# Routed expert output stores move from the sync queue to the scalar queue, with a new schedule for the quad loads on the sync queue

A Trainium2 kernel in raw Bass, reviewed for correctness before it was run.

## The reference

~~~python
import numpy as np
import jax
import jax.numpy as jnp
def _softmax(x, axis=-1):
    return jax.nn.softmax(x, axis=axis)
def _gelu(x):
    return jax.nn.gelu(x, approximate=True)
def _silu(x):
    return jax.nn.silu(x)
def _sigmoid(x):
    return jax.nn.sigmoid(x)
def _layernorm(x, axis=-1, eps=1e-05):
    m = jnp.mean(x, axis=axis, keepdims=True)
    v = jnp.var(x, axis=axis, keepdims=True)
    return (x - m) / jnp.sqrt(v + eps)
def _scatter_add(tgt, idx, src, axis=0):
    return tgt.at[idx].add(src)
def _segment_sum(src, seg, n):
    return jax.ops.segment_sum(src, seg, n)
kernel_name = 'mk_macaron_d1_jaxref_r4_f7536b'
def setup_inputs(seed: int=0):
    np.random.seed(seed)
    _w = jnp.asarray
    def _L0_attn_setup():
        import jax, jax.numpy as jnp
        import numpy as np
        D_MODEL = 256
        D_STATE = 64
        D_HEAD = 64
        N_HEADS = 16
        D_INNER = D_HEAD * N_HEADS
        K = 4
        BATCH = 4
        SEQ = 1024
        LN_EPS = 1e-05
        def _ssd_scan(xh, Bm, Cm, A_param):
            A_disc = jnp.exp(-jnp.exp(A_param))
            def step(h, inp):
                x_t, B_t, C_t = inp
                h = h * A_disc + B_t[:, None, None, :] * x_t[..., None]
                y_t = jnp.einsum('bhdn,bn->bhd', h, C_t)
                return (h, y_t)
            b = xh.shape[0]
            h0 = jnp.zeros((b, N_HEADS, D_HEAD, D_STATE), xh.dtype)
            xs = (jnp.swapaxes(xh, 0, 1), jnp.swapaxes(Bm, 0, 1), jnp.swapaxes(Cm, 0, 1))
            _, ys = jax.lax.scan(step, h0, xs)
            return jnp.swapaxes(ys, 0, 1)
        key = jax.random.key(seed)
        k0, k1, k2, k3, k4 = jax.random.split(key, 5)
        x = jax.random.normal(k0, (BATCH, SEQ, D_MODEL), jnp.float32)
        in_proj_w = jax.random.normal(k1, (2 * D_INNER + 2 * D_STATE, D_MODEL), jnp.float32) / np.sqrt(D_MODEL).astype(np.float32)
        conv_w = jax.random.normal(k2, (D_INNER, 1, K), jnp.float32) * 0.5
        conv_b = jax.random.normal(k3, (D_INNER,), jnp.float32) * 0.1
        A_param = jnp.broadcast_to(-jnp.log(jnp.arange(1, D_STATE + 1, dtype=jnp.float32))[None, None, :], (N_HEADS, D_HEAD, D_STATE))
        ln_w = jnp.ones((D_INNER,), jnp.float32)
        ln_b = jnp.zeros((D_INNER,), jnp.float32)
        out_proj_w = jax.random.normal(k4, (D_MODEL, D_INNER), jnp.float32) / np.sqrt(D_INNER).astype(np.float32)
        return {'x': x, 'in_proj_w': in_proj_w, 'conv_w': conv_w, 'conv_b': conv_b, 'A_param': A_param, 'ln_w': ln_w, 'ln_b': ln_b, 'out_proj_w': out_proj_w}
    _L0_attn_in = _L0_attn_setup()
    def _L0_ffn_setup():
        import jax, jax.numpy as jnp
        import numpy as np
        B, S, H = (1, 512, 256)
        E, K = (16, 4)
        G, TG = (4, 2)
        I_MOE = 128
        N_SH = 2
        SCALE = 2.5
        def _mlp(x, gw, uw, dw):
            return jax.nn.silu(x @ gw.T) * (x @ uw.T) @ dw.T
        def _route(x2d, router_weight, e_bias):
            T = x2d.shape[0]
            scores = jax.nn.sigmoid(x2d @ router_weight.T)
            sc = scores + e_bias[None, :]
            group_scores = jnp.sum(jax.lax.top_k(sc.reshape(T, G, E // G), 2)[0], axis=-1)
            _, gidx = jax.lax.top_k(group_scores, TG)
            gmask = jnp.zeros((T, G), sc.dtype).at[jnp.arange(T)[:, None], gidx].set(1.0)
            smask = jnp.repeat(gmask, E // G, axis=1)
            masked = jnp.where(smask > 0, sc, 0.0)
            _, tidx = jax.lax.top_k(masked, K)
            tw = jnp.take_along_axis(scores, tidx, axis=1)
            tw = tw / (jnp.sum(tw, axis=-1, keepdims=True) + 1e-20)
            tw = tw * SCALE
            return (tidx, tw)
        def _moe_forward(hidden_states, router_weight, e_bias, gate_w, up_w, down_w, sh_gate_w, sh_up_w, sh_down_w):
            orig_shape = hidden_states.shape
            x = hidden_states.reshape(-1, H)
            T = x.shape[0]
            tidx, tw = _route(x, router_weight, e_bias)
            g = jnp.einsum('th,eih->tei', x, gate_w)
            u = jnp.einsum('th,eih->tei', x, up_w)
            h = jax.nn.silu(g) * u
            yo = jnp.einsum('tei,ehi->teh', h, down_w)
            combine = jnp.zeros((T, E), tw.dtype).at[jnp.arange(T)[:, None], tidx].add(tw)
            routed = jnp.einsum('te,teh->th', combine, yo)
            shared = _mlp(hidden_states.reshape(-1, H), sh_gate_w, sh_up_w, sh_down_w)
            return (routed + shared).reshape(orig_shape)
        key = jax.random.key(seed)
        ks = jax.random.split(key, 9)
        s = 0.02
        return {'hidden_states': jax.random.normal(ks[0], (B, S, H), jnp.float32), 'router_weight': jax.random.normal(ks[1], (E, H), jnp.float32) * s, 'e_bias': jnp.zeros((E,), jnp.float32), 'gate_w': jax.random.normal(ks[2], (E, I_MOE, H), jnp.float32) * s, 'up_w': jax.random.normal(ks[3], (E, I_MOE, H), jnp.float32) * s, 'down_w': jax.random.normal(ks[4], (E, H, I_MOE), jnp.float32) * s, 'sh_gate_w': jax.random.normal(ks[5], (N_SH * I_MOE, H), jnp.float32) * s, 'sh_up_w': jax.random.normal(ks[6], (N_SH * I_MOE, H), jnp.float32) * s, 'sh_down_w': jax.random.normal(ks[7], (H, N_SH * I_MOE), jnp.float32) * s}
    _L0_ffn_in = _L0_ffn_setup()
    _d = {'L0_attn_x': _L0_attn_in['x'], 'L0_attn_in_proj_w': _L0_attn_in['in_proj_w'], 'L0_attn_conv_w': _L0_attn_in['conv_w'], 'L0_attn_conv_b': _L0_attn_in['conv_b'], 'L0_attn_A_param': _L0_attn_in['A_param'], 'L0_attn_ln_w': _L0_attn_in['ln_w'], 'L0_attn_ln_b': _L0_attn_in['ln_b'], 'L0_attn_out_proj_w': _L0_attn_in['out_proj_w'], 'L0_ffn_router_weight': _L0_ffn_in['router_weight'], 'L0_ffn_e_bias': _L0_ffn_in['e_bias'], 'L0_ffn_gate_w': _L0_ffn_in['gate_w'], 'L0_ffn_up_w': _L0_ffn_in['up_w'], 'L0_ffn_down_w': _L0_ffn_in['down_w'], 'L0_ffn_sh_gate_w': _L0_ffn_in['sh_gate_w'], 'L0_ffn_sh_up_w': _L0_ffn_in['sh_up_w'], 'L0_ffn_sh_down_w': _L0_ffn_in['sh_down_w']}
    _x0 = _d['L0_attn_x']
    _d['L0_attn_x'] = jax.random.normal(jax.random.fold_in(jax.random.key(seed), 1), (4, 1024, 256), dtype=_x0.dtype)
    del _x0
    return _d
def reference(L0_attn_x, L0_attn_in_proj_w, L0_attn_conv_w, L0_attn_conv_b, L0_attn_A_param, L0_attn_ln_w, L0_attn_ln_b, L0_attn_out_proj_w, L0_ffn_router_weight, L0_ffn_e_bias, L0_ffn_gate_w, L0_ffn_up_w, L0_ffn_down_w, L0_ffn_sh_gate_w, L0_ffn_sh_up_w, L0_ffn_sh_down_w):
    def _L0_attn_ref(x, in_proj_w, conv_w, conv_b, A_param, ln_w, ln_b, out_proj_w):
        import jax, jax.numpy as jnp
        import numpy as np
        D_MODEL = 256
        D_STATE = 64
        D_HEAD = 64
        N_HEADS = 16
        D_INNER = D_HEAD * N_HEADS
        K = 4
        BATCH = 4
        SEQ = 1024
        LN_EPS = 1e-05
        def _ssd_scan(xh, Bm, Cm, A_param):
            A_disc = jnp.exp(-jnp.exp(A_param))
            def step(h, inp):
                x_t, B_t, C_t = inp
                h = h * A_disc + B_t[:, None, None, :] * x_t[..., None]
                y_t = jnp.einsum('bhdn,bn->bhd', h, C_t)
                return (h, y_t)
            b = xh.shape[0]
            h0 = jnp.zeros((b, N_HEADS, D_HEAD, D_STATE), xh.dtype)
            xs = (jnp.swapaxes(xh, 0, 1), jnp.swapaxes(Bm, 0, 1), jnp.swapaxes(Cm, 0, 1))
            _, ys = jax.lax.scan(step, h0, xs)
            return jnp.swapaxes(ys, 0, 1)
        b, L, _ = x.shape
        xBC = x @ in_proj_w.T
        xc = xBC[..., :D_INNER]
        z = xBC[..., D_INNER:2 * D_INNER]
        Bm = xBC[..., 2 * D_INNER:2 * D_INNER + D_STATE]
        Cm = xBC[..., 2 * D_INNER + D_STATE:]
        xt = jnp.swapaxes(xc, 1, 2)
        y = jax.lax.conv_general_dilated(xt, conv_w, window_strides=(1,), padding=[(K - 1, 0)], feature_group_count=D_INNER, dimension_numbers=('NCH', 'OIH', 'NCH'))
        xc = jnp.swapaxes(y + conv_b[None, :, None], 1, 2)
        xc = jax.nn.silu(xc)
        xh = xc.reshape(b, L, N_HEADS, D_HEAD)
        yssd = _ssd_scan(xh, Bm, Cm, A_param).reshape(b, L, D_INNER)
        yg = yssd * jax.nn.silu(z)
        mu = yg.mean(-1, keepdims=True)
        var = yg.var(-1, keepdims=True)
        yn = (yg - mu) / jnp.sqrt(var + LN_EPS) * ln_w + ln_b
        return yn @ out_proj_w.T
    def _L0_ffn_ref(hidden_states, router_weight, e_bias, gate_w, up_w, down_w, sh_gate_w, sh_up_w, sh_down_w):
        import jax, jax.numpy as jnp
        import numpy as np
        B, S, H = (1, 512, 256)
        E, K = (16, 4)
        G, TG = (4, 2)
        I_MOE = 128
        N_SH = 2
        SCALE = 2.5
        def _mlp(x, gw, uw, dw):
            return jax.nn.silu(x @ gw.T) * (x @ uw.T) @ dw.T
        def _route(x2d, router_weight, e_bias):
            T = x2d.shape[0]
            scores = jax.nn.sigmoid(x2d @ router_weight.T)
            sc = scores + e_bias[None, :]
            group_scores = jnp.sum(jax.lax.top_k(sc.reshape(T, G, E // G), 2)[0], axis=-1)
            _, gidx = jax.lax.top_k(group_scores, TG)
            gmask = jnp.zeros((T, G), sc.dtype).at[jnp.arange(T)[:, None], gidx].set(1.0)
            smask = jnp.repeat(gmask, E // G, axis=1)
            masked = jnp.where(smask > 0, sc, 0.0)
            _, tidx = jax.lax.top_k(masked, K)
            tw = jnp.take_along_axis(scores, tidx, axis=1)
            tw = tw / (jnp.sum(tw, axis=-1, keepdims=True) + 1e-20)
            tw = tw * SCALE
            return (tidx, tw)
        def _moe_forward(hidden_states, router_weight, e_bias, gate_w, up_w, down_w, sh_gate_w, sh_up_w, sh_down_w):
            orig_shape = hidden_states.shape
            x = hidden_states.reshape(-1, H)
            T = x.shape[0]
            tidx, tw = _route(x, router_weight, e_bias)
            g = jnp.einsum('th,eih->tei', x, gate_w)
            u = jnp.einsum('th,eih->tei', x, up_w)
            h = jax.nn.silu(g) * u
            yo = jnp.einsum('tei,ehi->teh', h, down_w)
            combine = jnp.zeros((T, E), tw.dtype).at[jnp.arange(T)[:, None], tidx].add(tw)
            routed = jnp.einsum('te,teh->th', combine, yo)
            shared = _mlp(hidden_states.reshape(-1, H), sh_gate_w, sh_up_w, sh_down_w)
            return (routed + shared).reshape(orig_shape)
        return _moe_forward(hidden_states, router_weight, e_bias, gate_w, up_w, down_w, sh_gate_w, sh_up_w, sh_down_w)
    x = L0_attn_x
    x = x + 0.5 * _L0_ffn_ref(_layernorm(x, axis=-1), L0_ffn_router_weight, L0_ffn_e_bias, L0_ffn_gate_w, L0_ffn_up_w, L0_ffn_down_w, L0_ffn_sh_gate_w, L0_ffn_sh_up_w, L0_ffn_sh_down_w)
    x = x + _L0_attn_ref(_layernorm(x, axis=-1), L0_attn_in_proj_w, L0_attn_conv_w, L0_attn_conv_b, L0_attn_A_param, L0_attn_ln_w, L0_attn_ln_b, L0_attn_out_proj_w)
    x = x + 0.5 * _L0_ffn_ref(_layernorm(x, axis=-1), L0_ffn_router_weight, L0_ffn_e_bias, L0_ffn_gate_w, L0_ffn_up_w, L0_ffn_down_w, L0_ffn_sh_gate_w, L0_ffn_sh_up_w, L0_ffn_sh_down_w)
    return x
_drawn_inputs = setup_inputs
def setup_inputs(seed=0):
    import zlib
    import numpy as np
    out = dict(_drawn_inputs(seed))
    spreads = {'L0_attn_ln_w': (1.0, 0.2), 'L0_attn_ln_b': (0.0, 0.1), 'L0_ffn_e_bias': (0.0, 0.52)}
    factors = {'L0_ffn_router_weight': 8.0,
     'L0_ffn_gate_w': 4.041,
     'L0_ffn_up_w': 4.003,
     'L0_ffn_down_w': 4.011,
     'L0_ffn_sh_gate_w': 3.55,
     'L0_ffn_sh_up_w': 3.536,
     'L0_ffn_sh_down_w': 3.525}
    for name, (base, spread) in spreads.items():
        noise = np.random.default_rng([zlib.crc32(name.encode()), seed]).standard_normal(out[name].shape)
        drawn = base * np.exp(spread * noise) if base else spread * noise
        out[name] = jnp.asarray(drawn.astype(out[name].dtype))
    for name, factor in factors.items():
        out[name] = (out[name] * factor).astype(out[name].dtype)
    return out
~~~

## The kernel before

This version passed the check below.

Parts that the change does not touch are left out, as marked.

~~~python
from contextlib import ExitStack
from dataclasses import dataclass, field
import math
import concourse.bass as bass
from concourse import mybir
P = 128
D = 256
KT = D // P
TOK = 4096
TILE = 512
SUB = TILE // P
NT = TOK // TILE
E = 16
SH = 2
NU = SH + E
GROUPS = 4
EPG = E // GROUPS
NB = TOK // P
GT = (3, 3, 2)
NG = len(GT)
TILE0 = [sum(GT[0:g]) for g in range(NG)]
GB = [SUB * n for n in GT]
GMAX = max(GB)
NP = NB // 2
PAIR0 = [2 * t for t in TILE0]
PAD = E * (P - 1)
BLOCKS = [sum(GB[0:g + 1]) for g in range(NG)]
TILES = -(-((4 * TOK + PAD + (E - 4) * (P - 1)) // P) // 4) * 4
READY = [(4 * P * n - PAD) // P // 4 * 4 for n in BLOCKS[0:-1]] + [TILES]
USED = [-(-((4 * P * n + PAD) // P) // 4) * 4 for n in BLOCKS[0:-1]] + [TILES]
TILE_AT = [0] + READY[0:-1]
RP = [(b - a) // 2 for a, b in zip(TILE_AT, READY)]
XQ = 4
YO = 4
GBUF = 4
RESTS = 6 * NB
PIECES_W = [(0, SH), (SH, SH + 6), (SH + 6, SH + 11), (SH + 11, NU)]
FIRST_NORMALIZE = {("route", 5): 3, ("both", 6): 4, ("both", 8): 5, ("shared", 2): 6, ("shared", 3): 7}
SECOND_NORMALIZE = {("route", 1): 2, ("shared", 2): 3, ("both", 6): 4, ("both", 8): 5, ("route", 10): 6, ("shared", 4): 7}
HEAD = 7
START = HEAD - 1
AHEAD = 2
TURN_H = 2
DOWN_ROUTED = 4
DOWN_SHARED = 3
COMBINE = 4
DIRECT = 3
PER = 6
WORDS = [(2 * n + PER - 1) // PER for n in RP]
LOGITS = ((0, 0), (1, 0), (0, 2 * P))
ROUND = 12582912.0
SENTINEL = -3.0e38
TAKEN = -2.0e38
LN_EPS = 1e-5
DI = 1024
CT = DI // P
NST = 64
HALF = P // 2
TAPS = 4
BATCH = 4
PAIRS = DI // 2
COL_Z, COL_BC, COL_CB = DI, 2 * DI, 2 * DI + P
NCOL = 2 * DI + 2 * P
MAX_RATE = 1.25
# ... lines 65 to 68 left out
ALU = mybir.AluOpType
ACT = mybir.ActivationFunctionType
AX = mybir.AxisListType
# ... lines 72 to 82 left out
    for r in range(0, 6):
        yield "route", r
    for r in range(0, 2 if fresh else 4):
        yield "shared", r
    for r in range(6, 10):
        yield "both", r
    for r in range(10, 12):
        yield "route", r
    if fresh:
        for r in range(2, 4):
            yield "shared", r
    else:
        yield "shared", 4
    for r in range(12, 16):
        yield "route", r
    if fresh:
        yield "shared", 4
    yield "shared", 5
    if fresh:
        for r in (10, 11):
            yield "shared", r
    for g in range(NG):
        for i in range(RP[g]):
            yield "routed", (g, i)
        if g == 0 and not fresh:
            for r in (10, 11):
                yield "shared", r
    for r in (12, 13, 14, 15):
        yield "shared", r
UNITS_OF = {"route": 0, "both": SH, "shared": SH, "routed": 1}
@dataclass
class Slot:
    event: int
    first: bool
    last: bool
    unit: int | None = None
    turns: list = field(default_factory=list)
    turn_h: int | None = None
    down: int | None = None
class Slots:
    def __init__(self, events):
        self.events = events
        self.slots, self.first, self.of_unit, self.units, self.of_output = [], {}, [], [], []
        outputs = [(kind, n) for kind, n in events if kind != "route"]
        for k in range(START, len(events)):
            kind, n = events[k]
            self.first[k] = len(self.slots)
            for u in range(max(1, UNITS_OF[kind])):
                slot = Slot(k, u == 0, u + 1 >= UNITS_OF[kind])
                if UNITS_OF[kind]:
                    slot.unit = len(self.units)
                    self.units.append((kind, n, u))
                    self.of_unit.append(len(self.slots))
                self.slots.append(slot)
        self.count = len(self.slots)
        for k in range(START + 1, len(events)):
            self.slots[self.turned_in(k)].turns.append(k)
        done = [s for s in self.slots if s.unit is not None and s.last]
        for yy, slot in enumerate(done):
            routed = self.units[slot.unit][0] == "routed"
            if routed:
                self.slots[self.of_unit[slot.unit] + TURN_H].turn_h = slot.unit
            at = self.of_unit[slot.unit] + (DOWN_ROUTED if routed else DOWN_SHARED)
            if at >= self.count:
                at = len(self.slots)
                self.slots.append(Slot(len(events), False, False))
            self.slots[at].down = yy
            self.of_output.append(slot.unit)
    def turned_in(self, k):
        return max(self.first[k] - AHEAD, 0)
    def routed_before(self, j):
        return sum(kind == "routed" for kind, _, _ in self.units[0:j])
    def of_pair(self, n):
        return [self.of_unit[j] for j, (kind, _, _) in enumerate(self.units) if kind == "routed"][n]
    def combine(self, g, b):
        return self.of_pair(USED[g] // 2 - 1) + DOWN_ROUTED + COMBINE + 8 * b // 5
    def stored_ahead_of(self, g, b):
        late = [n for n in range(sum(RP)) if self.of_pair(n) + DOWN_ROUTED >= self.combine(g, b) + 1]
        return late[0] if late else sum(RP)
class Places:
    def __init__(self, nc, label, base):
        self.nc, self.label, self.end, self.of = nc, label, base, {}
    def put(self, name, shape, dt=F32, at=None):
        start = self.end if at is None else at
        size = (math.prod(shape[1:]) * 4 + 31) // 32 * 32
        if at is None:
            self.end += size
        self.of[name] = start
        return self.nc.alloc_sbuf_tensor_at(f"{self.label}_{name}", shape, dt, offset=start)
def ffn_stage(nc, whole, consts, label, base, banks, src, dst, scratch, w, shared_sems, nth, spots=None):
    ident, upper, ones_m = consts["ident"], consts["upper"], consts["ones"]
    places = Places(nc, label, base)
    def sb(name, shape, dt=F32):
        return places.put(name, shape, dt, spots and spots[name])
    def sem(name):
        if name not in shared_sems:
            shared_sems[name] = whole.enter_context(nc.semaphore(f"ffn_{name}"))
        return shared_sems[name]
    def sems(name, n):
        return [sem(f"{name}{i}") for i in range(n)]
    xT_ps, gu_ps, hT_ps, y_ps = banks
    fresh = nth == 0
    xT_bank = [xT_ps[:, 0], xT_ps[:, 1]] if fresh else [hT_ps[:, 0], xT_ps[:, 1]]
    hT_bank = [hT_ps[:, 0], hT_ps[:, 1]] if fresh else [hT_ps[:, 1], xT_ps[:, 0]]
    LAST = tuple(("shared", r) for r in (12, 13, 14, 15))
    EVENTS = list(ffn_events(fresh))
    OUTPUTS = [(kind, n) for kind, n in EVENTS if kind != "route"]
    def turned(k):
        return xT_bank[k % 2 if fresh or k >= HEAD else 0]
    wgu = sb("wgu", [P, E, KT, 2 * P])
    wd = sb("wd", [P, E, D])
    xq = sb("xq", [P, XQ, SUB, D])
    yo = sb("yo", [P, YO, TILE])
    xn = sb("xn", [P, NB, D])
    xin = sb("xin", [P, NT, SUB, D])
    gbuf = sb("gbuf", [P, GBUF, 4, D])
    xT = sb("xT", [P, 2, TILE])
    sg = sb("sg", [P, 2, 2 * P])
    h = sb("h", [P, 2, 2 * P])
    hT = sb("hT", [P, 4, 2 * P])
    wgu_sh = sb("wgu_sh", [P, SH, KT, 2 * P])
    wd_sh = sb("wd_sh", [P, SH, D])
    blank = gbuf[:, 0]
    score_of = [sb("score0", [P, GMAX * E]), sb("score1", [P, GMAX * E])]
    sc_of = sb("sc", [P, GMAX * E])
    pmax_of = sb("pmax", [P, GMAX * GROUPS * 2])
    pmin_of = sb("pmin", [P, GMAX * GROUPS * 2])
    top1_of = sb("top1", [P, GMAX * GROUPS])
    mid1_of = sb("mid1", [P, GMAX * GROUPS])
    mid2_of = sb("mid2", [P, GMAX * GROUPS])
    gsum_of = sb("gsum", [P, GMAX * GROUPS])
    grank_of = sb("grank", [P, GMAX * GROUPS])
    beats_of = sb("beats", [P, GMAX * GROUPS])
    gmask_of = sb("gmask", [P, GMAX * GROUPS], U32)
    seek_of = sb("seek", [P, GMAX * (E + 4)])
    found_of = sb("found", [P, GMAX * (E + 4)])
    top8_of = sb("top8", [P, GMAX * 8])
    mask_of = sb("mask", [P, GMAX * E])
    wt_of = sb("wt", [P, GMAX * E])
    tsum_of = sb("tsum", [P, GMAX])
    counts_of = sb("counts", [P, 2 * GMAX * E])
    tot_of = sb("tot", [P, GMAX * E])
    run_of = sb("run", [P, GMAX * E])
    s8_of = sb("s8", [P, GMAX * 8])
    si_of = sb("si", [P, 3 * GMAX * 4], I32)
    wr = sb("wr", [P, KT, E])
    bias = sb("bias", [P, E])
    later = sb("later", [P, GROUPS])
    half_neg = sb("half_neg", [P, SUB])
    idle = sb("idle", [P, RESTS])
    bn = sb("bn", [P, SUB, 6])
    mv = sb("mv", [P, NT, SUB, 2])
    var = sb("var", [P, NT, SUB])
    rstd = sb("rstd", [P, NT, SUB])
    nbias = sb("nbias", [P, NT, SUB])
    bounds = sb("bounds", [P, NG * 2 * E])
    sign = sb("sign", [P, NG * 2 * E])
    sizes = sb("sizes", [P, 2 * E])
    starts = sb("starts", [P, 2 * E])
# ... lines 242 to 244 left out
    seg = [seg_long, seg_long, seg_short]
    rows = [sb(f"rows{g}", [P, GB[g], 4], U32) for g in range(NG)]
    w4 = [sb(f"w4_{g}", [P, GB[g], 4]) for g in range(NG)]
    e_of = sb("e_of", [P, 1])
    words = [sb(f"words{g}", [1, WORDS[g]], I32) for g in range(NG)]
    small_in = sem("small_in")
    w_in = sems("w_in", len(PIECES_W))
    init_done = sem("init_done")
    filled = sems("filled", NG)
    x_in = sems("x_in", NT)
    q_in = sems("q_in", XQ)
    var_ready = sem("var_ready")
    rstd_ready = sem("rstd_ready")
    nbias_ready = sem("nbias_ready")
    xn_ready = sem("xn_ready")
    xT_in_psum = sem("xT_in_psum")
    xT_ready = sem("xT_ready")
    logits_in_psum = sem("logits_in_psum")
    score_ready = sem("score_ready")
    mask_ready = sem("mask_ready")
    counts_in_psum = sem("counts_in_psum")
    counts_copied = sem("counts_copied")
    rows_ready = sem("rows_ready")
    weights_ready = sem("weights_ready")
    e_ready = sem("e_ready")
    words_in_psum = sem("words_in_psum")
    words_ready = sem("words_ready")
    scattered = sems("scattered", NG)
    slot_done = sem("slot_done")
    silu_done = sem("silu_done")
    gated = sem("gated")
    hT_copied = sem("hT_copied")
    part_out = sem("part_out")
    y_out = sem("y_out")
    yo_stored = sems("yo_stored", YO)
    gathered = sems("gathered", GBUF)
    combined = sem("combined")
    stored = sems("stored", NT)
    chain = sem("chain")
    xg, yg = scratch["xg"], scratch["yg"]
    src_v = src.rearrange("(t p s) d -> t p s d", p=P, s=SUB)
    dst_v = dst.rearrange("(t p s) d -> t p s d", p=P, s=SUB)
    xg_v, yg_v = (a.rearrange("(q p s) d -> q p s d", p=P, s=SUB) for a in (xg, yg))
    at_event = {e: k for k, e in enumerate(EVENTS)}
    FILL = [0] + [n // 4 for n in USED]
    FINAL = [("shared", 14), ("shared", 15)]
    ROUTES = [(k, n) for k, (kind, n) in enumerate(EVENTS) if kind in ("route", "both")]
    COUNT_AT = [("shared", 0) if fresh else ("route", 5), ("route", 15), ("routed", (0, 5))]
    PACK_AT = [("both", 6) if fresh else ("shared", 3), ("shared", 5) if fresh else ("routed", (0, 1)), ("routed", (0, 11))]
    shifted = DIRECT if fresh else 0
    def group_of_pair(r):
        return max(g for g in range(NG) if PAIR0[g] <= r)
    def routed_before(g):
        return sum(RP[0:g])
    def routed_pair(n):
        g = max(g for g in range(NG) if routed_before(g) <= n)
        return g, n - routed_before(g)
    def outputs_before(kinds, yy):
        return sum(kind in kinds for kind, _ in OUTPUTS[0:yy])
    SLOTS = Slots(EVENTS)
    UNITS = SLOTS.units
    def after_event(k):
        return START if k < START else k + 1
    def sync(sp, other):
        def load_weights(piece):
            a, b = PIECES_W[piece]
            to_gu, to_d = (wgu_sh, wd_sh) if piece == 0 else (wgu[:, a - SH:b - SH], wd[:, a - SH:b - SH])
            sp.dma_start(to_gu.rearrange("p n k c -> p n (k c)"), w["gate_up"][:, a:b, :]).then_inc(w_in[piece], 16)
            sp.dma_start(to_d[:], w["down"][:, a:b, :]).then_inc(w_in[piece], 16)
        def fill(g):
            for q in range(FILL[g], FILL[g + 1]):
                sp.dma_start(xg_v[q], blank).then_inc(filled[g], 16)
        def load_quad(load):
            for g in range(NG):
                if 2 * load == routed_before(g):
                    sp.wait_ge(scattered[g], 16 * 4 * GB[g] * (nth + 1))
            if load >= XQ:
                sp.wait_ge(slot_done, SLOTS.turned_in(at_event["routed", routed_pair(2 * (load - XQ) + 1)]) + 1)
            sp.dma_start(xq[:, load % XQ], xg_v[load]).then_inc(q_in[load % XQ], 16)
        def store_y(n):
            sp.wait_ge(y_out, n + 1)
            sp.dma_start(yg_v[n // 2][:, 2 * (n % 2):2 * (n % 2) + 2, :],
                         yo[:, n % YO, :].rearrange("p (s d) -> p s d", s=2)).then_inc(yo_stored[n % YO], 16)
        def store_tile(t):
            sp.wait_ge(combined, SUB * (t + 1))
            sp.dma_start(dst_v[t], xin[:, t]).then_inc(stored[t], 16)
        sp.dma_start(wr[:], w["router"]).then_inc(small_in, 16)
        sp.dma_start(bias[:], w["e_bias"].partition_broadcast(P)).then_inc(small_in, 16)
        def load_tiles(ts):
            for t in ts:
                sp.dma_start(xin[:, t], src_v[t]).then_inc(x_in[t], 16)
        if fresh:
            load_tiles(range(NT))
            load_weights(0)
        else:
            load_tiles(range(4))
            load_weights(0)
            yield
            load_tiles(range(4, NT - 1))
            yield
            load_tiles((NT - 1,))
        next(other, None)
        if fresh:
            sp.wait_ge(init_done, 5)
            fill(0)
        for piece in range(1, len(PIECES_W)):
            load_weights(piece)
        if fresh:
            fill(1)
            fill(2)
        pairs = sum(RP)
        early = (DOWN_ROUTED + AHEAD) // 2
        for q in range(XQ + early):
            load_quad(q)
        ahead = [SLOTS.stored_ahead_of(group_of_pair(2 * t), SUB * (t + 1) - 1 - 2 * PAIR0[group_of_pair(2 * t)])
                 for t in range(TILE0[NG - 1])]
        for n in range(pairs):
            store_y(n)
            if n % 2 == 0 and XQ + early + n // 2 < pairs // 2:
                load_quad(XQ + early + n // 2)
            for t in range(TILE0[NG - 1]):
                if ahead[t] == n:
                    store_tile(t)
            if n == pairs - 16:
                next(other, None)
        next(other, None)
        for t in range(NT):
            if t >= TILE0[NG - 1] or ahead[t] == pairs:
                store_tile(t)
        for t in range(NT):
            sp.wait_ge(stored[t], 16)
    def gpsimd(pool, other):
        G = nc.gpsimd
        pool.wait_ge(consts["ready"], consts["count"])
        G.memset(half_neg[:], -0.5).then_inc(init_done, 1)
        G.memset(seg_long[:], 1.0).then_inc(init_done, 1)
        G.memset(seg_short[:], 1.0).then_inc(init_done, 1)
        G.memset(sign[:], 1.0).then_inc(init_done, 1)
        pool.wait_ge(init_done, 4)
        if fresh:
            G.memset(blank, 0.0).then_inc(init_done, 1)
        G.memset(seg_long[:, :, 0:1], 0.0).then_inc(init_done, 1)
        G.memset(seg_short[:, :, 0:1], 0.0).then_inc(init_done, 1)
        G.memset(sign[:, E - 1::E], 1.0 - E).then_inc(init_done, 1)
        pool.wait_ge(init_done, 7 + fresh)
        yield
        def rstd_of(t):
            pool.wait_ge(var_ready, t + 1)
            G.tensor_tensor(rstd[:, t], var[:, t], half_neg[:], ALU.pow).then_inc(rstd_ready, 1)
        rests = [0]
        def rest():
            G.memset(idle[:, rests[0]:rests[0] + 1], 0.0)
            rests[0] += 1
        def scatter(g, b):
            for k in range(4):
                G.indirect_dma_start(xg[0:USED[g] * P, :], bass.IndirectOffsetOnAxis(ap=rows[g][:, b, k:k + 1], axis=0),
                                     xn[:, SUB * TILE0[g] + b, :], None, bounds_check=USED[g] * P - 1,
                                     oob_is_err=False).then_inc(scattered[g], 16)
                if k < 3:
                    rest()
        def scatter_group(g):
            pool.wait_ge(rows_ready, g + 1)
            if fresh:
                pool.wait_ge(filled[g], 16 * (FILL[g + 1] - FILL[g]))
            for b in range(GB[g]):
                scatter(g, b)
                if fresh and g == 0 and b < 4:
                    rstd_of(4 + b)
                if not fresh and g == 0 and b in (1, 2, 4, 6):
                    rstd_of({1: 4, 2: 5, 4: 6, 6: 7}[b])
        def gather_group(g):
            upto = USED[g] // 2
            for s in range(YO):
                pool.wait_ge(yo_stored[s], 16 * len(range(s, upto, YO)))
            for b in range(GB[g]):
                n = SUB * TILE0[g] + b
                if n >= GBUF:
                    pool.wait_ge(combined, n - GBUF + 1)
                for k in range(4):
                    G.indirect_dma_start(gbuf[:, n % GBUF, k, :], None, yg[0:USED[g] * P, :],
                                         bass.IndirectOffsetOnAxis(ap=rows[g][:, b, k:k + 1], axis=0),
                                         bounds_check=USED[g] * P - 1,
                                         oob_is_err=False).then_inc(gathered[n % GBUF], 16)
                    if k < 3:
                        rest()
                if g == NG - 1 and b in (2, 3, 4):
                    next(other, None)
        if fresh:
            for t in range(4):
                rstd_of(t)
        else:
            for t in range(4):
                rstd_of(t)
                yield
        next(other, None)
        scatter_group(0)
        next(other, None)
        scatter_group(1)
        scatter_group(2)
        next(other, None)
        gather_group(0)
        gather_group(1)
        next(other, None)
        gather_group(2)
    def scalar(act, other):
        A = nc.scalar
        def normalize(t):
            act.wait_ge(x_in[t], 16)
            act.wait_ge(nbias_ready, t + 1 - shifted)
            for s in range(SUB):
                A.activation(xn[:, t * SUB + s, :], xin[:, t, s, :], ACT.Identity, bias=nbias[:, t, s:s + 1],
                             scale=rstd[:, t, s:s + 1]).then_inc(xn_ready, 1)
        def take_xT(k):
            if k <= START:
                act.wait_ge(xT_in_psum, k + 1)
            A.copy(xT[:, k % 2], turned(k)).then_inc(xT_ready, 1)
        def squash(g):
            if g == 0:
                act.wait_ge(logits_in_psum, 2 * GT[0])
            if g == 2:
                act.wait_ge(weights_ready, 1)
            bank, col = LOGITS[g]
            A.activation(score_of[g % 2][:, 0:GB[g] * E], hT_bank[bank][:, col:col + GB[g] * E],
                         ACT.Sigmoid).then_inc(score_ready, 1)
        def silu(j):
            if UNITS[j][0] == "routed":
                A.activation(sg[:, j % 2, :].rearrange("p (s i) -> p s i", s=2),
                             gu_ps[:, j % 2].rearrange("p (s c) -> p s c", s=2)[:, :, 0:P], ACT.Silu).then_inc(silu_done, 1)
            else:
                A.activation(sg[:, j % 2, :], gu_ps[:, j % 2, 0:2 * P], ACT.Silu).then_inc(silu_done, 1)
        def take_y(yy):
            n = SLOTS.routed_before(SLOTS.of_output[yy])
            if n >= YO:
                act.wait_ge(yo_stored[n % YO], 16 * (n // YO))
            A.copy(yo[:, n % YO, :], y_ps[:, yy % 2]).then_inc(y_out, 1)
        if fresh:
            act.wait_ge(init_done, 1)
            A.activation(sg[:, 0, 0:SUB], half_neg[:], ACT.Sigmoid)
            yield
        else:
            normalize(0)
            yield
        take_xT(0)
        yield
        if fresh:
            yield
        for k, (kind, n) in enumerate(EVENTS[0:START]):
            if fresh and n == 5:
                squash(0)
            take_xT(k + 1)
            if not fresh:
                yield
            if not fresh and n == 5:
                squash(0)
                yield
            if fresh and (kind, n) in FIRST_NORMALIZE:
                normalize(FIRST_NORMALIZE[kind, n])
            if n < 2 and not fresh:
                normalize(n + 1)
                yield
            if not fresh and (kind, n) in SECOND_NORMALIZE and n != 1:
                normalize(SECOND_NORMALIZE[kind, n])
        for s, slot in enumerate(SLOTS.slots):
            event = EVENTS[slot.event] if slot.event < len(EVENTS) else None
            if slot.first:
                if event in (("shared", 4), ("routed", (0, 0))):
                    next(other, None)
                if fresh and event in FIRST_NORMALIZE:
                    normalize(FIRST_NORMALIZE[event])
            act.wait_ge(slot_done, s + 1)
            if slot.unit is not None:
                silu(slot.unit)
            for k in slot.turns:
                take_xT(k)
            if slot.down is not None and OUTPUTS[slot.down][0] == "routed":
                take_y(slot.down)
            if slot.last:
                if event == ("route", 11):
                    squash(1)
                if event == ("route", 15):
                    squash(2)
                if not fresh and event in SECOND_NORMALIZE:
                    normalize(SECOND_NORMALIZE[event])
                if event in LAST:
                    next(other, None)
    def vector(dve, other):
        V = nc.vector
        links = [0]
        def link(ins):
            links[0] += 1
            ins.then_inc(chain, 1)
            dve.wait_ge(chain, links[0])
        def new_chain():
            dve.sem_clear(chain)
            links[0] = 0
        def statistics(t):
            new_chain()
            dve.wait_ge(x_in[t], 16)
            for s in range(SUB):
                link(V.bn_stats(bn[:, s, :], xin[:, t, s, :]))
            for s in range(SUB):
                link(V.bn_aggr(mv[:, t, s, :], bn[:, s, :]))
            V.tensor_scalar(var[:, t], mv[:, t, :, 1], LN_EPS, None, ALU.add).then_inc(var_ready, 1)
        def shift_of(t):
            dve.wait_ge(rstd_ready, t + 1)
            V.scalar_tensor_tensor(out=nbias[:, t], in0=mv[:, t, :, 0], scalar=-1.0, in1=rstd[:, t],
                                   op0=ALU.mult, op1=ALU.mult).then_inc(nbias_ready, 1)
        def normalize(t):
            dve.wait_ge(rstd_ready, t + 1)
            for s in range(SUB):
                V.tensor_scalar(xn[:, t * SUB + s, :], xin[:, t, s, :], mv[:, t, s, 0:1], rstd[:, t, s:s + 1],
                                ALU.subtract, ALU.mult).then_inc(xn_ready, 1)
        def by_block(tile, g, c):
            return tile[:, 0:GB[g] * c].rearrange("p (s c) -> p s c", c=c)
        def by_group(tile, g):
# ... lines 560 to 562 left out
        def route_group_sums(g):
# ... lines 564 to 567 left out
            link(V.tensor_tensor(by_block(sc_of, g, E), by_block(score_of[g % 2], g, E),
                                 bias[:].unsqueeze(1).broadcast_to([P, GB[g], E]), ALU.add))
            link(V.tensor_tensor(pmax, v[:, :, :, 0:EPG:2], v[:, :, :, 1:EPG:2], ALU.max))
            link(V.tensor_tensor(pmin, v[:, :, :, 0:EPG:2], v[:, :, :, 1:EPG:2], ALU.min))
            link(V.tensor_tensor(top1, pmax[:, :, :, 0], pmax[:, :, :, 1], ALU.max))
            link(V.tensor_tensor(mid1, pmax[:, :, :, 0], pmax[:, :, :, 1], ALU.min))
            link(V.tensor_tensor(mid2, pmin[:, :, :, 0], pmin[:, :, :, 1], ALU.max))
            link(V.tensor_tensor(mid1, mid1, mid2, ALU.max))
            link(V.tensor_tensor(gsum, top1, mid1, ALU.add))
        def route_group_ranks(g):
# ... lines 578 to 590 left out
        def route_top_experts(g):
            new_chain()
            seek, found, top8 = by_block(seek_of, g, E + 4), by_block(found_of, g, E + 4), by_block(top8_of, g, 8)
            for s in range(GB[g]):
                ins = V.max(top8[:, s, :], seek[:, s, :])
            link(ins)
            link(V.memset(top8[:, :, 4:8], SENTINEL))
# ... lines 598 to 606 left out
        def place_bases(g):
# ... lines 608 to 617 left out
            if g:
                link(V.tensor_tensor(space[:], n, space[:], ALU.subtract))
                link(V.tensor_scalar(space[:], space[:], 0.0, None, ALU.max))
            link(V.tensor_scalar(full, new, 1.0 / P, -63.5 / P, ALU.mult, ALU.add))
            link(V.tensor_scalar(full, full, ROUND, None, ALU.add))
# ... lines 623 to 640 left out
        def place_rows(g):
# ... lines 642 to 659 left out
            for s in range(GB[g]):
                ins = V.max(s8[:, s, :], slot[:, s, :])
            link(ins)
            link(V.tensor_scalar(s0.rearrange("p (s k) -> p s k", k=4), s8[:, :, 0:4], -1.0, None, ALU.add))
# ... lines 664 to 715 left out
        def take_hT(s, j):
            dve.wait_ge(slot_done, s + 1)
            V.tensor_copy(hT[:, j % 4], hT_bank[SLOTS.routed_before(j) % 2][:, 0:2 * P]).then_inc(hT_copied, 1)
        def take_part(s, yy):
            dve.wait_ge(slot_done, s + 1)
# ... lines 721 to 876 left out
        for k in range(START):
# ... lines 878 to 880 left out
            after(k)
        for s, slot in enumerate(SLOTS.slots):
            if slot.first and EVENTS[slot.event] == ("routed", (0, 0)):
                next(other, None)
# ... lines 885 to 890 left out
            for g in range(NG - 1):
                for b in range(GB[g]):
                    if SLOTS.combine(g, b) == s:
                        combine(g, b)
            if slot.last:
# ... lines 896 to 899 left out
    def tensor(pe, other):
        T = nc.tensor
        def turn_x(k):
            kind, n = EVENTS[k]
            if kind == "routed":
                load = (routed_before(n[0]) + n[1]) // 2
                pe.wait_ge(q_in[load % XQ], 16 * (load // XQ + 1))
                of = [xq[:, load % XQ, 2 * (n[1] % 2) + s, :] for s in range(2)]
            else:
                pe.wait_ge(xn_ready, SUB * (n // 2 + 1))
# ... lines 910 to 957 left out
        def turn_h(j):
            n = SLOTS.routed_before(j)
            pe.wait_ge(gated, j + 1)
            if n >= 2:
# ... lines 962 to 965 left out
        def down(yy, experts):
            j = SLOTS.of_output[yy]
            if UNITS[j][0] == "routed":
                pe.wait_ge(hT_copied, SLOTS.routed_before(j) + 1)
            else:
                pe.wait_ge(gated, j + 1)
            if yy >= 2:
                if OUTPUTS[yy - 2][0] == "routed":
                    pe.wait_ge(y_out, outputs_before(("routed",), yy - 1))
                else:
                    pe.wait_ge(part_out, outputs_before(("both", "shared"), yy - 1))
# ... lines 977 to 1000 left out
        for k, (kind, n) in enumerate(EVENTS[0:START]):
            early = n == 5 or not fresh
            if early:
                router(k, n).then_inc(logits_in_psum, 1)
            turn_x(k + 1).then_inc(xT_in_psum, 1)
            if not fresh:
                yield
            if not early:
                router(k, n).then_inc(logits_in_psum, 1)
        experts, word = {}, {}
        for s, slot in enumerate(SLOTS.slots):
            k = slot.event
            kind, n = EVENTS[k] if k < len(EVENTS) else (None, None)
# ... lines 1014 to 1053 left out
    return dict(sync=sync, gpsimd=gpsimd, scalar=scalar, vector=vector, tensor=tensor, places=places,
                stored=stored, yo_stored=yo_stored, part_out=part_out)
def attn_stage(nc, whole, consts, label, first, banks, src, dst, scratch, w, used):
    ident = consts["ident"]
# ... lines 1058 to 1061 left out
    def sem(name):
        return whole.enter_context(nc.semaphore(f"{label}_{name}"))
    xu_ps, zy_ps, mm_ps, y_ps = banks
    K = 1024
# ... lines 1066 to 1077 left out
    S = sb("S", [P, DI], F32, "xin", 20 * K)
# ... lines 1079 to 1142 left out
    HALF_COL = NCOL // 2
    PIECES = [(HALF_COL, NCOL), (0, HALF_COL)]
    SPLIT = [(0, 3 * P), (3 * P, HALF_COL)]
# ... lines 1146 to 1150 left out
    INIT_P = 16
# ... lines 1152 to 1248 left out
    def gpsimd(pool, after_it):
# ... lines 1250 to 1257 left out
        G = nc.gpsimd
# ... lines 1259 to 1313 left out
        pool.wait_ge(s["init_a"], 1)
        G.tensor_scalar(rate[:], rate[:], -1.0, -MAX_RATE, ALU.mult, ALU.max).then_inc(s["rate_ready"], 1)
        yield
        pool.wait_ge(s["init_v"], 1)
# ... lines 1318 to 1385 left out
    def scalar(act, after_it):
        A = nc.scalar
# ... lines 1388 to 1460 left out
        act.wait_ge(s["w_out"], 16)
        for n in range(YO):
            act.wait_ge(first["yo_stored"][n], 16 * len(range(n, sum(RP), YO)))
        for j in range(CT):
            ins = A.activation(wout[:, j, 0, :], wout_raw[:, j, :], ACT.Identity, scale=vecs[:, 1, j:j + 1])
# ... lines 1466 to 1561 left out
    def vector(dve, after_it):
        V = nc.vector
# ... lines 1564 to 1638 left out
        link(V.tensor_tensor(rates3, rates3, row_a.unsqueeze(1).broadcast_to([P, CT, NST]), ALU.not_equal))
        link(V.tensor_reduce(flag_f[:, 0:1], rates_a, AX.X, ALU.max))
        dve.wait_ge(s["row_exp"], 1)
        link(V.tensor_scalar(grow_a, grow_a, MAX_RATE, None, ALU.is_gt))
        link(V.tensor_reduce(flag_f[:, 1:2], grow_a, AX.X, ALU.max))
        V.tensor_tensor(flag_f[:, 0:1], flag_f[:, 0:1], flag_f[:, 1:2], ALU.add).then_inc(s["init_v"], 1)
        dve.wait_ge(s["flag_sum"], 1)
# ... lines 1646 to 1650 left out
        yield
        for n in range(YO):
            dve.wait_ge(first["yo_stored"][n], 16 * len(range(n, sum(RP), YO)))
        rest_of_w(0)
        for t in range(2):
# ... lines 1656 to 1997 left out
def second_spots(first, attn):
    K = 1024
    spots = dict(first)
    spots.update(xin=attn["xs"], xn=attn["g"], xT=attn["x_ln"], wgu=attn["win_lo"], wd=attn["win_hi"], xq=attn["m_hi"],
                 yo=attn["c_twice"], gbuf=attn["bo_hi"], sg=attn["xT_lo"] + 4 * K, h=attn["xT_lo"] + 6 * K,
                 hT=attn["xT_hi"] + 4 * K, wgu_sh=attn["tap0"], wd_sh=first["wd_sh"])
    def fill(at, limit, names):
# ... lines 2005 to 2018 left out
def program(nc, x, in_proj, out_proj, conv_w, conv_b, ln_w, ln_b, A, A_pairs, gate_up, down, router, e_bias, out):
    def scratch(name, shape):
        return nc.dram_tensor(name, shape, F32, kind="Internal").ap()
# ... lines 2022 to 2025 left out
    with ExitStack() as whole:
        def const(name, shape):
            return whole.enter_context(nc.sbuf_tensor(name, shape, F32))
        ident, upper, ones = const("ident", [P, P]), const("upper", [P, P]), const("ones", [P, P])
        row_no, nibble = const("row_no", [P, NG]), const("nibble", [P, max(WORDS)])
        ready = whole.enter_context(nc.semaphore("ident_ready"))
        pool, steps = nc.gpsimd, [0]
# ... lines 2033 to 2046 left out
        for r in range(PER):
            step(pool.affine_select(out=nibble[:], in_=nibble[:], compare_op=ALU.not_equal, fill=16.0 ** r, base=-r,
                                    pattern=[[-PER, max(WORDS)]], channel_multiplier=1))
        consts = dict(ident=ident, upper=upper, ones=ones, row_no=row_no, nibble=nibble, ready=ready, count=steps[0],
                      ident_ready=ready, ident_count=steps[0])
# ... lines 2052 to 2054 left out
        banks = [whole.enter_context(nc.psum_tensor(f"ps{i}", [P, 2, TILE], F32)) for i in range(4)]
# ... lines 2056 to 2086 left out
def kernel(**inputs):
# ... lines 2088 to 2102 left out
    arrays = dict(
# ... lines 2104 to 2110 left out
        A=i[attn + "A_param"].reshape(DI, NST),
# ... lines 2112 to 2119 left out
    for name, a in arrays.items():
        data[f"in_{name}"] = np.ascontiguousarray(a)
        args.append(nc.dram_tensor(f"in_{name}", a.shape, mybir.dt.from_np(a.dtype), kind="ExternalInput").ap())
    args.append(nc.dram_tensor("out", (TOK, D), F32, kind="ExternalOutput").ap())
# ... lines 2124 to 2127 left out
~~~

## The change

The stores of routed expert outputs to `yg` shared the sync queue with the quad loads, so a load waiting for the second group's scatter also held back every later store. The change has the scalar engine issue each store itself, right after the copy that fills its `yo` slot and after waiting for that copy's `y_out` increment. The sync queue keeps the quad loads and the tile stores, in an order fixed at build time, with the loads placed by `load_behind` and `stored_by`. It waits on `y_out` only before handing over to the next stage's code.

~~~diff
--- before.py
+++ after.py
@@ -158,8 +158,10 @@
         return self.of_pair(USED[g] // 2 - 1) + DOWN_ROUTED + COMBINE + 8 * b // 5
     def stored_ahead_of(self, g, b):
         late = [n for n in range(sum(RP)) if self.of_pair(n) + DOWN_ROUTED >= self.combine(g, b) + 1]
         return late[0] if late else sum(RP)
+    def stored_by(self, n):
+        return max(m for m in range(n) if self.of_pair(m) + DOWN_ROUTED < self.of_pair(n) - AHEAD - 1)
 class Places:
     def __init__(self, nc, label, base):
         self.nc, self.label, self.end, self.of = nc, label, base, {}
     def put(self, name, shape, dt=F32, at=None):
@@ -320,12 +322,8 @@
                     sp.wait_ge(scattered[g], 16 * 4 * GB[g] * (nth + 1))
             if load >= XQ:
                 sp.wait_ge(slot_done, SLOTS.turned_in(at_event["routed", routed_pair(2 * (load - XQ) + 1)]) + 1)
             sp.dma_start(xq[:, load % XQ], xg_v[load]).then_inc(q_in[load % XQ], 16)
-        def store_y(n):
-            sp.wait_ge(y_out, n + 1)
-            sp.dma_start(yg_v[n // 2][:, 2 * (n % 2):2 * (n % 2) + 2, :],
-                         yo[:, n % YO, :].rearrange("p (s d) -> p s d", s=2)).then_inc(yo_stored[n % YO], 16)
         def store_tile(t):
             sp.wait_ge(combined, SUB * (t + 1))
             sp.dma_start(dst_v[t], xin[:, t]).then_inc(stored[t], 16)
         sp.dma_start(wr[:], w["router"]).then_inc(small_in, 16)
@@ -357,17 +355,22 @@
         for q in range(XQ + early):
             load_quad(q)
         ahead = [SLOTS.stored_ahead_of(group_of_pair(2 * t), SUB * (t + 1) - 1 - 2 * PAIR0[group_of_pair(2 * t)])
                  for t in range(TILE0[NG - 1])]
+        second = routed_before(1) // 2
+        load_behind = [max(2 * (q - XQ - early), SLOTS.stored_by(2 * second) if q >= second else 0)
+                       for q in range(pairs // 2)]
         for n in range(pairs):
-            store_y(n)
-            if n % 2 == 0 and XQ + early + n // 2 < pairs // 2:
-                load_quad(XQ + early + n // 2)
+            for q in range(XQ + early, pairs // 2):
+                if load_behind[q] == n:
+                    load_quad(q)
             for t in range(TILE0[NG - 1]):
                 if ahead[t] == n:
                     store_tile(t)
             if n == pairs - 16:
+                sp.wait_ge(y_out, n + 1)
                 next(other, None)
+        sp.wait_ge(y_out, pairs)
         next(other, None)
         for t in range(NT):
             if t >= TILE0[NG - 1] or ahead[t] == pairs:
                 store_tile(t)
@@ -476,8 +479,11 @@
             n = SLOTS.routed_before(SLOTS.of_output[yy])
             if n >= YO:
                 act.wait_ge(yo_stored[n % YO], 16 * (n // YO))
             A.copy(yo[:, n % YO, :], y_ps[:, yy % 2]).then_inc(y_out, 1)
+            act.wait_ge(y_out, n + 1)
+            A.dma_start(yg_v[n // 2][:, 2 * (n % 2):2 * (n % 2) + 2, :],
+                        yo[:, n % YO, :].rearrange("p (s d) -> p s d", s=2)).then_inc(yo_stored[n % YO], 16)
         if fresh:
             act.wait_ge(init_done, 1)
             A.activation(sg[:, 0, 0:SUB], half_neg[:], ACT.Sigmoid)
             yield
~~~

## The check

The check is the build for the chip, then a run in the instruction-level simulator with its race detector on. The run must end, and the outputs must be finite and agree with the reference within bounds. The ways it can end:

A. it passes
B. a data race: two accesses to the same memory (SBUF, PSUM or DRAM) that nothing orders, a PSUM bank conflict among them
C. a semaphore race: a wait that different increments can meet, or an increment or clear that is not ordered with a wait and can change what the wait sees
D. deadlock or hang: instructions wait on each other for ever, whether the build finds the cycle, the simulator stops, or the run times out
E. NaN or inf turns up in an output or on the way
F. wrong values: finite, but they differ from the reference by more than the check allows
G. a read of memory that was never written or still holds another tile's data, or an access out of bounds
H. the build refuses the kernel: no space, an operand or instruction that the hardware rules do not allow, or a check of the builder such as low-precision accumulation
I. the chip stops the program with an error

## The review, before the run

**Copy to store, on `yo` (most changed).** `A.copy(yo[:, n % YO, :], ...)` increments `y_out`. `act.wait_ge(y_out, n + 1)` then precedes `A.dma_start`. Program order alone would not let a DMA read what ACT has just written, and the wait supplies the missing order. Only `take_y` increments `y_out`, once per routed output, so at copy n the count is exactly n+1. The wait depends only on an earlier ACT instruction, so it cannot block for ever.

**Reuse of `yo`.** The copy for n >= 4 still waits for `yo_stored[n % YO]` at `16 * (n // YO)`. That is every earlier store of the slot, so two stores on one semaphore are never in flight together. The Trainium skill's DMA page ("DMA: Bandwidth & Descriptors") warns that such sharing makes a count ambiguous; it does not arise here.

**Which pairs are stored.** `n = SLOTS.routed_before(SLOTS.of_output[yy])` runs 0..77 in order (`RP` = 16, 24, 38). The address `yg_v[n // 2][:, 2 * (n % 2):...]` is the old one. Each pair is stored once.

**Gathers.** Pool waits for the stores below `USED[g] // 2` = 32, 56, 78. A slot's next store is issued only after all its earlier stores have landed, so a later increment cannot meet the wait early.

**Quad loads.** There are 39 quads. 0..6 go up front and 7..38 in the loop. `second` is 8. In the fresh stage `stored_by(16)` needs m+4 < 13, giving 8; in the other stage four shared slots lie between, giving 12.
- `load_behind` is 0 for quad 7, then max(2(q-7), 8 or 12), up to 62 for quad 38. It never decreases and stays below 78, so every quad is loaded once and in order.
- The first tile store is at n = 40 (then 47, 53, 64, 71, 77), so loads and tile stores keep their former relative order.
- The delay now only reorders Python iterations, because nothing in the loop waits per n except at 62. It is redundant but harmless.

**Loads without the `y_out` wait.** Overwriting `xq` is still guarded by `slot_done` for the last pair of quad `load - XQ`. Quads 0, 8 and 20 still wait for their group's `scattered`. PE reaches the next use of a `q_in` semaphore only after the previous load was consumed.

**Deadlock.** SP has strictly fewer waits than before. A load held on `scattered[1]` no longer holds stores. `store_tile(0)` needs combine at slot `of_pair(43)`, served by quads already loaded. ACT's last stage copy, pair 77, falls at slot `of_pair(77)+4`. Its store is issued before that slot's `next(other, None)`, so the next stage's full `yo_stored` wait on ACT can be met.

**Order lost by removing SP's waits.** SP still has `y_out` >= 63 at n = 62 and 78 before the later handover, as before. PE keeps its own `y_out` waits for the `y_ps` banks. Engines that wait on `yo_stored` now inherit ACT's history instead of SP's. ACT has seen `slot_done` through the store's slot, and PE had seen `q_in`, which follows the `scattered` waits. So `xn` and `xq` reuse stays covered.

**Second pass.** ACT's stores to `yg` follow PE work that depends on loads SP issued after the first pass's `stored` waits, hence after its gathers.

**Build and rules.** The skill's same DMA page lists ACT beside SP as a hardware descriptor queue. The transfer is plain fp32 without a cast. Shapes are unchanged. `stored_by` never sees an empty set. Numerics are untouched.

**Least trusted place.** The clear of `y_out` between the passes lies in omitted lines, and ACT is a new waiter on it. ACT's last `y_out` wait precedes store 77, and Pool, DVE and SP all follow that store through `yo_stored`, `combined` and `stored`. ACT also waits on later `slot_done` values and on `yo_stored` in the middle stage. A clear ordered after those is ordered after the new wait too.

Chances: A 85%, B 5%, C 4%, D 2%, E 0.5%, F 1%, G 0.5%, H 1.5%, I 0.5%.

Forecast: A

## The result

The version passed the check. It also gave the right result on a Trainium2 chip.

## Which parts matter

Each of these was run through the same check:

- the change without its part at lines 324 to 327 (from `def store_y(n):`) of the kernel before: passed the check
- the change without its part at lines 369 to 370 (from `next(other, None)`) of the kernel before: failed with a data race ("RaceCondition: Single-core race (core 0) / WRITE(at_xs_161) without proper synchronization with prior op READ(f1_wd_92) which is PE instruction #1274, but this WRITE is only synchronized with PE instructions through #1272. The current op is SDMA packets on HWDGE queue of SP (qSPDynamicHW) engines 0,1,2,3,4,5,6,7,8,9,10,11,12,13,14,15 (#113 on engine 0). / Prior Instruction I-17898 :  PE Matmult out=[dt.float32@ps3_set+768:[[1024, 128], [1, 256]]] in=[dt.float32@f1_wd_92_set:R[PE_tmp_17896][[4096, 128], [1, 256]], dt.float32@f1_hT_101_set+384:[[1024, 128]")
- the change without its part at lines 480 to 480 (from `if fresh:`) of the kernel before: deadlocked ("DeadlockException: Deadlock detected! / simulate(): machine quiescent with 19 timeline(s) still parked — deadlock: /   core 0 I-2229: parked on SemWait { wait: SyncWait { sync_type: semaphore, id: 147, ant_name: Some("ffn_yo_stored0"), wait_mode: sem_ge_imm, wait_value: Some(128), wait_reg: None }, receive_overhead_ns: 8 }")

## Why

**The new store reads a finished copy.** In `take_y`, `A.copy(yo[:, n % YO, :], y_ps[:, yy % 2]).then_inc(y_out, 1)` is followed by `act.wait_ge(y_out, n + 1)` and only then by `A.dma_start(...)`. Among the printed lines, only `take_y` increments `y_out`, once per routed output. The count is therefore n+1 exactly when copy n has finished. Program order on ACT would not show that the bytes have landed. A version with the DMA kept and this wait dropped was not run.

**The `yo` slot is not overwritten early.** The old wait `act.wait_ge(yo_stored[n % YO], 16 * (n // YO))` still stands before the copy. At most one store per slot is in flight, and each adds 16.

**The gathers are still fed.** Leaving out the three added lines in `take_y` deadlocked on `ffn_yo_stored0` with wait value 128. Among the printed lines, the store in ACT's `take_y` is the change's only incrementer, since SP no longer calls `store_y`. Pool's `gather_group(0)` comes later in its own stream and waits `16 * len(range(s, upto, YO))`. With `upto` = 64 // 2 = 32 and s = 0 that is 16 * 8 = 128. ACT itself would already stop at n = 4 for a count of 16, so its own wait for 128 at n = 32 cannot be the one printed. The waiter holds out for an increment that no printed instruction makes any more.

**SP's handover to the next stage.** This is the place with the least room. In the kernel before, `store_y` held `sp.wait_ge(y_out, n + 1)` for every pair. That wait did two jobs: it guarded the read of `yo`, and it kept SP behind PE before `next(other, None)` let the attention stage issue its loads. Moving the store takes both jobs away. The change puts the second back with `sp.wait_ge(y_out, n + 1)` at n = 62 and `sp.wait_ge(y_out, pairs)` after the loop.

Without the part at lines 369 to 370, the place of these two waits, the run failed. An SP DMA wrote `at_xs_161` while a PE matmul's read of `f1_wd_92` was not ordered before it. SP was synchronised with PE only through #1272, and the reader was #1274.

The operands fit a late routed output. `f1_hT_101_set+384` is the second half of `hT` slot 1, and `ps3_set+768` is the second half of the odd `y_ps` bank. Pair 77 is unit 24 + 77 = 101, with 101 % 4 = 1, and output 12 + 77 = 89, which is odd. Pairs 73, 69 and so on fit as well.

With the wait, the chain is complete: PE finishes the down matmul, ACT waits `slot_done` and copies, `y_out` reaches 78, SP proceeds.

**The quad loads.** Each of quads 7 to 38 gets one `load_behind` value, from 0 to 62, in non-decreasing order, so each is issued once. `slot_done` still guards reuse of `xq`.

**Dead code.** Keeping the unused `store_y` definition passed, so its removal has no effect of its own.

**Not settled.** The failing run does not separate the two restored waits. By count the later one is the likelier need. Quad 38, loaded at n = 62, already waits for slot `of_pair(69) - 2`, which is `of_pair(67)` and holds the down of pair 63. This assumes that `slot_done` counts whole slots, which lies in lines left out. Neither wait was run alone.

## On a chip

The result says that this version also gave the right output on a Trainium2 chip, so correctness there rests on that run. The simulator pass alone would not show whether the ACT-issued stores cost ACT time; the DMA skill page says DMAs from SP and ACT share the same 16 engines, and no timing is shown.

## The review in hindsight

The forecast was right. Two steps carried it. The first was the copy-to-store wait, "so at copy n the count is exactly n+1". The second was "SP still has `y_out` >= 63 at n = 62 and 78 before the later handover, as before", under the heading of order lost by removing SP's waits. The run without those waits raced, which confirms that this was the order at stake.

There is one real weakness. The review named the handover waits without saying what they protect. The printed code offers a lead: `next(other, None)` lets another stage issue DMAs on SP, and `attn_stage` places its buffers at chosen offsets, as with `S` at `"xin"`. The overlap of `xs` with the first stage's `wd` lies in lines left out. The review gave "Least trusted" to the clear of `y_out`; the runs put the thin margin at the handover, where without those waits SP's order with PE ended two PE instructions before the reported reader.

## What to carry to other kernels

When a DMA moves from one queue to another, list everything its old wait ordered, including later instructions on the old queue that reuse memory. Here the store's own wait had also held back the next stage's loads, and the change without the explicit replacement waits raced. Check too that every waiter on the moved DMA's semaphore still has an incrementer: without the store on its new engine the kernel deadlocked.
